# Layer norm, differential attention and a gated quantised feed-forward over eight batches

A Trainium2 kernel in raw Bass, and a series of changes to it. Each change is traced through the code, then its result is given.

The kernel walks through eight batches of 512 tokens, with 32 steps per batch: four head groups of eight steps each. In each step the tensor engine issues scores some steps ahead while steps remain, then the fills that PLAN assigns to that step (projection, feed-forward or output products) into two alternating PSUM banks, then attend for the step. The scalar engine computes exponentials and the high halves of fp16 splits, the vector engine most low halves and the bias sums, and GpSimd the low halves of the values, the normalising factors and the gating. The sync queue issues loads, stores and transposing DMAs, and several buffers are views of one another, such as t2 in v32 and aqT in xres and res. Each engine runs its own queue, and semaphores counted by step, fill or row order the accesses.

## The inputs

The reference program's inputs, by name, type and shape:

~~~text
L0_attn_hidden_states: float32 [8, 512, 512]
L0_attn_Wqkv_w: float32 [4096, 512]
L0_attn_Wqkv_b: float32 [4096]
L0_attn_lambda_q1: float32 [128]
L0_attn_lambda_k1: float32 [128]
L0_attn_lambda_q2: float32 [128]
L0_attn_lambda_k2: float32 [128]
L0_attn_subln_w: float32 [256]
L0_attn_out_w: float32 [512, 2048]
L0_attn_out_b: float32 [512]
L0_ffn_weight: float32 [512, 512]
L0_ffn_bias: float32 [512]
~~~

## The kernel

This version passes the check below. Parts that the changes do not touch are left out, as marked.

~~~python
import math
from collections import namedtuple
from contextlib import ExitStack
import concourse.bass as bass
from concourse import mybir
F32 = mybir.dt.float32
F16 = mybir.dt.float16
BF16 = mybir.dt.bfloat16
I32 = mybir.dt.int32
ALU = mybir.AluOpType
ACT = mybir.ActivationFunctionType
AX = mybir.AxisListType
MAX_REDUCE = bass.bass_isa.ReduceOp.max
P = 128
B, S, HID = 8, 512, 512
NT = S // P
NC = HID // P
G = 4
CH = 4096
D = 128
E = 2 * D
QC, KC, VC = 0, 16, 24
OC = 16
STEPS = 8
NS = G * STEPS
LAYER = 1
LAMBDA_INIT = 0.8 - 0.6 * math.exp(-0.3 * LAYER)
EPS = 1e-5
HID_ROOT = math.sqrt(HID) * 1.001
EXP_MASK = 0x7F800000
X_SCALE = 16.0
ON_SCALE = 2.0 ** 11
SQ_SCALE = 2.0 ** -4 / ON_SCALE
MASKED = -2.0 ** 126
BIG = 2.0 ** 127
AHEAD = 2
PH = 4 - AHEAD
ROUND = (22 << 23) + (1 << 22)
QUANT = 6
QLINKS = 5
W_STEP = 5
X_STEP = 5
FFN_STEP = 10
QUANT_AT = {(s + ds, slot): [(k + a, op) for a, op in ops] for s, k in ((1, 0), (3, 2)) for ds, slot, ops in (
    (0, "maxima", [(0, 0), (0, 1), (0, 2), (0, 3)]),
    (0, "projected", [(0, 4), (0, 5), (1, 0), (1, 1), (1, 2), (1, 3)]),
    (1, "projected", [(1, 4), (1, 5)]))}
NORM_AT = {7: range(NT)}
PROJ_AT = tuple(range(STEPS))
PROJ = [("k", 0), ("k", 1), ("q", 0), ("q", 1), ("q", 2), ("q", 3), ("v", 0), ("v", 1)]
LAST_PIECES = [[(0, 1), (1, 2), (2, 3), (3, 4), (4, 6), (6, 9), (9, 12), (12, 16)], [(0, 16)]]
LAST_STEP = 3 * STEPS - 2
def schedule(has_prev, has_next):
    steps = [[] for _ in range(NS)]
    for g in (1, 2, 3):
        at = (None, PROJ_AT, PROJ_AT[:6] + (7, 8), (0, 1, 1, 2, 3, 3, 4, 5))[g]
        for s, (kind, j) in zip(at, PROJ):
            steps[(g - 1) * STEPS + s].append((kind, g, j))
    for k in range(NT):
        if has_prev:
            steps[2 * k + 1].append(("out", 0, k))
        steps[FFN_STEP + k].append(("ffn", 0, k))
    if has_next:
        last = 3 * STEPS
        for s, (kind, j) in zip(PROJ_AT, PROJ):
            steps[last + s].append((kind, 0, j))
    else:
        pieces = [(k, p) for k in range(NT - 2) for p in range(len(LAST_PIECES[k]))]
        for s, (k, p) in enumerate(pieces):
            steps[LAST_STEP + s].insert(0, ("last", p, k))
    return steps
PROLOGUE = [(kind, 0, j) for kind, j in PROJ]
X_SPLIT = {15: 0, 17: 1, 18: 2, 19: 3}
X_TURN = {21: (0, 1), 22: (2, 3)}
Fill = namedtuple("Fill", "kind g j n hi v ffn gate out bank prev")
def plan():
    n = hi = v = ffn = 0
    used, held, bank = [-1, -1], None, 1
    rows = []
    for b in range(-1, B):
        steps = schedule(b > 0, b < B - 1) if b >= 0 else [PROLOGUE]
        for step in steps:
            row = []
            for kind, g, j in step:
                gate = 4 * b + j
                out = 4 * b + (j if kind == "last" else j - NT)
                bank = held if kind == "last" and g else 1 - (bank if held is None else held)
                row.append(Fill(kind, g, j, n, hi, v, ffn, gate, out, bank, used[bank]))
                if kind == "last":
                    held = bank if LAST_PIECES[j][g][1] < OC else None
                used[bank] = n
                n += 1
                hi += kind in ("q", "k")
                v += kind == "v"
                ffn += kind == "ffn"
            rows.append(row)
    end = []
    for k in (NT - 2, NT - 1):
        bank = 1 - bank
        end.append(Fill("out", 0, k, n, 0, 0, 0, 0, (B - 1) * NT + k, bank, used[bank]))
        used[bank] = n
        n += 1
    return rows[0], rows[1:], end
FIRST, PLAN, END = plan()
assert len(FIRST) % 2 == 0
NSTEPS = B * NS
def place(n):
    return n // NS, n % NS // STEPS, n % STEPS, (n % STEPS // 2 + 1) * P
def fill_of(kind, b, g, j):
    rows = [FIRST, *PLAN]
    lo = max(0, b * NS + 1 - (NS // 4 if g == 0 and kind in ("q", "k", "v") else 0))
    for row in rows[lo:lo + NS + NS // 4]:
        for f in row:
            if (f.kind, f.g, f.j) == (kind, g, j):
                return f.n
    raise KeyError((kind, b, g, j))
WB = 2 * NC * G
OB = OC * HID // 512
SETUP_BANKS = 4
def setup_order():
    order = [("w", n) for n in range(8)]
    i = 0
    for n in range(8, WB):
        order.append(("w", n))
        if n % 3 == 2 and n >= 14:
            order.append(("fill", i))
            i += 1
    return order + [("fill", m) for m in range(i, len(PROLOGUE))] + [("scores", 0)] + [("o", n) for n in range(OB)] \
        + [("ahead", 0)]
def build(nc, x_d, wqkv_d, bqkv_d, lq1_d, lk1_d, lq2_d, lk2_d, sub_d, ow_d, ob_d, fw_d, fb_d, out_d):
# ... lines 131 to 133 left out
    with ctx:
        def sb(name, shape, dt):
            return ctx.enter_context(nc.sbuf_tensor(name, shape, dt))
        def sem(name):
            return ctx.enter_context(nc.semaphore(name))
# ... lines 139 to 145 left out
        qkv16 = qkv[:].bitcast(F16).rearrange("p (u n) -> p u n", u=2)
        qT = [qkv16[:, u, 0:4096].rearrange("p (s c t) -> p s c t", s=2, c=4) for u in range(2)]
        kT = [qkv16[:, u, 4096:6144].rearrange("p (s c t) -> p s c t", s=2, c=2) for u in range(2)]
        vv = [qkv16[:, u, 6144:8192].rearrange("p (s k e) -> p s k e", s=2, k=NT) for u in range(2)]
        xin = sb("xin", [P, NT, HID], F32)
        aq = sb("aq", [P, NT, HID], BF16)
        gate = sb("gate", [P, NT, HID], F32)
        pp = sb("pp", [P, S], F32)
        ph = sb("ph", [P, PH, 2 * S], F16)
        pT = sb("pT", [P, AHEAD, 2 * NT, P], F16)
        on = sb("on", [P, 2, 2, 2, P], F16)
        junk = sb("junk", [P, E], BF16)
        v32 = sb("v32", [P, 2, E], F32)
        res = sb("res", [P, HID], F32)
        xres = sb("xres", [P, HID], F32)
        ident = sb("ident", [P, P], F32)
        mask = sb("mask", [P, S], BF16)
        vbias = sb("vbias", [P, G, E], F32)
        obias = sb("obias", [P, HID], F32)
        fbias = sb("fbias", [P, HID], F32)
        bnat = v32[0:34, 0, 0:P]
        lam4, lam2 = pp, v32[:, 1, :]
        t2 = v32[:].rearrange("p a e -> p (a e)")
        aqT = [t[:].bitcast(BF16)[:, u * HID:(u + 1) * HID].rearrange("p (a t) -> p a t", a=NC)
               for t in (xres, res) for u in range(2)]
        xh = [t[:].bitcast(F16).rearrange("p (s h) -> p s h", s=2) for t in (res, xres)]
        xh += [aq[:, 2 * u:2 * u + 2, :].bitcast(F16) for u in range(2)]
        spare = pT[:, 1, :, :].rearrange("p c t -> p (c t)").bitcast(F32)
        bT = spare[:, 0:34]
        babs, bgrp, bound = [spare[:, 64 + 32 * t:96 + 32 * t].rearrange("p (g c) -> p g c", g=G) for t in range(3)]
        amax = sb("amax", [P, G, 8], F32)
        scl = sb("scl", [P, G, 8], F32)
        bsc = sb("bsc", [P, G, 8], F32)
        ssc = sb("ssc", [P, 16], F32)
        small = sb("small", [P, 64], F32)
        neglam, sigma, cout = small[:, 0:1], small[:, 1:2], small[:, 2:3]
# ... lines 182 to 202 left out
        rstd = sb("rstd", [P, NT, 3], F32)
        am = sb("am", [P, 3, 16], F32)
        ps = ctx.enter_context(nc.psum_tensor("ps", [P, 8, 512], F32))
        fbank = [ps[:, 0, :], ps[:, 1, :]]
        sc_ps = [ps[:, 2:4, :], ps[:, 4:6, :]]
        o_ps = [ps[:, 6, 0:E], ps[:, 7, 0:E]]
        ld_small = sem("ld_small")
        ld_lam = sem("ld_lam")
        ld_bias = sem("ld_bias")
        ld_w = [sem(f"ld_w{n}") for n in range(16)]
        ld_ow = [sem(f"ld_ow{n}") for n in range(8)]
        ld_fw = sem("ld_fw")
        ld_x = sem("ld_x")
# ... lines 216 to 258 left out
        veps = sem("veps")
        rstd_done = sem("rstd_done")
        centred = sem("centred")
        xn_done = sem("xn_done")
        xh_hi = sem("xh_hi")
        xh_lo = sem("xh_lo")
        xT_done = [sem(f"xT_done{k}") for k in range(NT)]
        aT_done = [sem(f"aT_done{k}") for k in range(NT)]
        wT_done = sem("wT_done")
        q_link = sem("q_link")
        step_done = sem("step_done")
        q_added = sem("q_added")
        round_done = sem("round_done")
        q_done = sem("q_done")
        block = ctx.enter_context(nc.Block())
        def wait(eng, s, value):
            if isinstance(value, int) and value <= 0:
                return
            eng.wait_ge(s, value)
        def slot(kind, n):
            t = n if kind == "w" else n + 4
            base = qkv if t < 8 else heads
            return base[:, (t % 8) * 1024:(t % 8 + 1) * 1024].rearrange("p (a n) -> p a n", a=2)
        def setup_bank(m):
            return ps[:, 4 + m % SETUP_BANKS, :]
        def tile_chunk(n):
            g, kind = n // 4, n % 4
            return [KC + 2 * g, QC + 4 * g, QC + 4 * g + 2, VC + 2 * g][kind]
        def chunk_of(kind, g, j):
            return {"q": QC + 4 * g, "k": KC + 2 * g, "v": VC + 2 * g}[kind] + j
        def scol(kind, g, j):
            return {"k": 0, "q": 2, "v": 6}[kind] + (j if kind != "v" else 0)
        def dst(kind, g, j, part):
            return (qT if kind == "q" else kT)[g % 2][:, part, j, :]
        @block.sync
        def _(sp):
            sp.dma_start(bnat[0:32, :], bqkv_d.rearrange("(c p) -> c p", p=P)).then_inc(ld_small, 16)
            sp.dma_start(bnat[32:34, :], sub_d.rearrange("(c p) -> c p", p=P)).then_inc(ld_small, 16)
            def load_w(n):
                c = tile_chunk(n)
                sp.dma_start(slot("w", n), wqkv_d[c * P:(c + 2) * P, :].rearrange("(a p) h -> p a h", p=P))\
                  .then_inc(ld_w[n], 16)
            sp.dma_start(xin[:], x_v[0]).then_inc(ld_x, 16)
            for n, v in enumerate((lq1_d, lk1_d, lq2_d, lk2_d)):
                sp.dma_start(lam4[:, n * D:(n + 1) * D], v.partition_broadcast(P)).then_inc(ld_lam, 16)
# ... lines 304 to 307 left out
            sp.dma_start(obias[:], ob_d.partition_broadcast(P)).then_inc(ld_bias, 16)
            sp.dma_start(fbias[:], fb_d.partition_broadcast(P)).then_inc(ld_bias, 16)
            def transpose_x(n):
                k = n % NT
                sp.wait_ge(xh_lo, n + 1)
                sp.dma_start_transpose(xT[:, :, :, k * P:(k + 1) * P].rearrange("p s a t -> p (s a) t"),
                                       xh[k].rearrange("p s h -> p (s h)")).then_inc(xT_done[k], 16)
            for k in range(NT):
                transpose_x(k)
            for n in range(4, 16):
                load_w(n)
            sp.dma_start(gate[:], fw_d.rearrange("(k p) h -> p k h", p=P)).then_inc(ld_fw, 16)
            for n in range(8):
                sp.wait_ge(su_sq, n // 4 + 2)
                sp.wait_ge(su_pe, 2 * (n + 5))
                nb, half = n // 2, n % 2
                sp.dma_start(slot("o", n), ow_d[nb * P:(nb + 1) * P, half * 1024:(half + 1) * 1024]
                             .rearrange("p (a n) -> p a n", a=2)).then_inc(ld_ow[n], 16)
            def transpose_p(n):
                w = place(n)[3]
                wait(sp, ph_lo, n + 1)
                wait(sp, pv_done, n - AHEAD + 1)
                sp.dma_start_transpose(pT[:, n % AHEAD, 0:2 * w // P, :], ph[:, n % PH, 0:2 * w])\
                  .then_inc(pT_done[n % AHEAD], 16)
            def transpose_o(n):
                b, g, r, _ = place(n)
                i, h = r // 2, r % 2
                wait(sp, on_lo, n + 1)
                if b and g == 0:
                    sp.wait_ge(fill_done, fill_of("out", b, 0, i) + 1)
                c = 4 * g + 2 * h
                sp.dma_start_transpose(oT[:, c:c + 2, :, i * P:(i + 1) * P].rearrange("p c s t -> p (c s) t"),
                                       on[:, h].rearrange("p c s t -> p (c s t)")).then_inc(oT_done[h], 16)
            def residual(b, k):
                sp.dma_start(xres[:], x_v[b, :, k, :]).then_inc(ld_res, 16)
            def store(b, k):
                sp.wait_ge(summed, b * NT + k + 1)
                sp.dma_start(out_v[b, :, k, :], res[:]).then_inc(res_free, 16)
            for n in range(AHEAD - 1):
                transpose_p(n)
            for n in range(NSTEPS):
                b, s = n // NS, n % NS
                if n + AHEAD - 1 < NSTEPS:
                    transpose_p(n + AHEAD - 1)
                if n == NSTEPS - 1:
                    store(b, 0)
                    residual(b, 1)
                if s == X_STEP and b + 1 < B:
                    sp.wait_ge(q_done, b * NT + 2 * NT if b else NT)
                    sp.dma_start(xin[:], x_v[b + 1]).then_inc(ld_x, 16)
                if b == 0 and W_STEP < s <= W_STEP + NT:
                    k = s - W_STEP - 1
                    sp.wait_ge(q_done, NT + k + 1)
                    sp.dma_start_transpose(wffn[:, :, k * P:(k + 1) * P], gate[:, k, :].bitcast(BF16)[:, 0:HID])\
                      .then_inc(wT_done, 16)
                for k in X_TURN.get(s, ()) if b + 1 < B else ():
                    sp.wait_ge(fill_done, fill_of("v", b, G - 1, k // 2) + 1)
                    transpose_x((b + 1) * NT + k)
                if s == 0 and b:
                    sp.wait_ge(xT_done[1], 16 * (b + 1))
                    residual(b - 1, 0)
                if b and s in (3, 5, 7, 9):
                    store(b - 1, (s - 3) // 2)
                    if s < 9:
                        residual(b - 1, (s - 1) // 2)
                if b == B - 1 and s == LAST_STEP:
                    residual(b, 0)
                for k in {FFN_STEP - 1: (0, 1), FFN_STEP: (2, 3)}.get(s, ()):
                    if k == 0:
                        sp.wait_ge(q_done, (b + 1) * NT + (NT if b else 0))
                    if k == 2:
                        sp.wait_ge(res_free, 16 + 16 * b * NT)
                    sp.dma_start_transpose(aqT[k], aq[:, k, :]).then_inc(aT_done[k], 16)
                if b and s < STEPS and s % 2:
                    continue
                if b and 0 < s <= STEPS:
                    transpose_o(n - 2)
                if n:
                    transpose_o(n - 1)
            transpose_o(NSTEPS - 1)
            for k in range(1, NT):
                if k > 1:
                    residual(B - 1, k)
                store(B - 1, k)
            sp.wait_ge(res_free, 16 + 16 * B * NT)
        @block.tensor
        def _(pe):
            mm, tr = nc.tensor.matmul, nc.tensor.transpose
            def split3(out, pairs, start=True, stop=True):
                n = len(pairs)
                for j, ((ah, al), (bh, bl)) in enumerate(pairs):
                    mm(out, ah, bh, start=start and j == 0, stop=False)
                    mm(out, ah, bl, start=False, stop=False)
                    last = mm(out, al, bh, start=False, stop=stop and j == n - 1)
                return last
            def fill(f):
                kind, g, j = f.kind, f.g, f.j
                wait(pe, fill_free, f.prev + 1)
                bank = fbank[f.bank]
                if kind in ("q", "k"):
                    c = chunk_of(kind, g, j)
                    ch = slice(c * P, (c + 1) * P)
                    last = split3(bank, [((wqkv[:, 0, a, ch], wqkv[:, 1, a, ch]), (xT[:, 0, a, :], xT[:, 1, a, :]))
                                         for a in range(NC)])
                elif kind == "v":
                    c = chunk_of(kind, g, 0)
                    ch = slice(c * P, (c + 2) * P)
                    for half in range(2):
                        tok = slice((2 * j + half) * P, (2 * j + half + 1) * P)
                        last = split3(bank[:, half * E:(half + 1) * E],
                                      [((xT[:, 0, a, tok], xT[:, 1, a, tok]), (wqkv[:, 0, a, ch], wqkv[:, 1, a, ch]))
                                       for a in range(NC)])
                elif kind == "ffn":
                    for a in range(NC):
                        last = mm(bank, aqT[j][:, a, :], wffn[:, a, :], start=a == 0, stop=a == NC - 1)
                else:
                    tok = slice(j * P, (j + 1) * P)
                    pairs = [((oT[:, c, 0, tok], oT[:, c, 1, tok]), (wout[:, 0, c, :], wout[:, 1, c, :]))
                             for c in range(OC)]
                    first, end = LAST_PIECES[j][g] if kind == "last" else (0, OC)
                    heads_in = f.out // NT * (G * NT) + j + 1
                    if first < OC - 4:
                        for h in range(2):
                            pe.wait_ge(oT_done[h], 16 * (heads_in + (G - 2) * NT))
                        last = split3(bank, pairs[first:min(end, OC - 4)], start=first == 0, stop=False)
                    if end == OC:
                        for h in range(2):
                            pe.wait_ge(oT_done[h], 16 * (heads_in + (G - 1) * NT))
                        last = split3(bank, pairs[OC - 4:], start=False)
                last.then_inc(fill_done, 1)
            def scores(n):
                b, g, r, w = place(n)
                i, h = r // 2, r % 2
                if r < 2 and n >= 2:
                    pe.wait_ge(fill_free, fill_of("q", b, g, 2 * h + 1) + 1)
                wait(pe, ph_lo, n - 1)
                for m in range(2):
                    q, k = qT[g % 2], kT[g % 2]
                    tok = slice(i * P, w)
                    out = sc_ps[n % 2][:, m, 0:w]
                    qh, ql = q[:, 0, 2 * h + m, tok], q[:, 1, 2 * h + m, tok]
                    mm(out, qh, k[:, 0, m, 0:w], start=True, stop=False)
                    mm(out, qh, k[:, 1, m, 0:w], start=False, stop=False)
                    last = mm(out, ql, k[:, 0, m, 0:w], start=False, stop=True)
                last.then_inc(scores_done, 1)
            def attend(n):
                b, g, r, w = place(n)
                i, u, t = r // 2, n % 2, n % AHEAD
                if r in (0, 4):
                    pe.wait_ge(v_lo, 8 * b + 2 * g + (1 if r == 0 else 2))
                pe.wait_ge(pT_done[t], 16 * (n // AHEAD + 1))
                wait(pe, on_lo, n - 1)
                v = vv[g % 2]
                split3(o_ps[u], [((pT[:, t, k, :], pT[:, t, i + 1 + k, :]), (v[:, 0, k, :], v[:, 1, k, :]))
                                 for k in range(i + 1)]).then_inc(pv_done, 1)
            pe.wait_ge(consts, 10)
            pe.wait_ge(ld_small, 32)
            tr(ps[:, 7, 0:34], bnat, ident[0:34, 0:34]).then_inc(su_bT, 1)
            pe.wait_ge(su_link, 1)
            for kind, n in setup_order():
                if kind == "fill":
                    if n == 0:
                        for k in range(NT):
                            pe.wait_ge(xT_done[k], 16)
                        pe.wait_ge(su_free, 8)
                    fill(FIRST[n])
                    continue
                if kind == "scores":
                    pe.wait_ge(fill_free, len(PROLOGUE) - 4)
                    scores(0)
                    continue
                if kind == "ahead":
                    pe.wait_ge(su_free, WB + OB)
                    pe.wait_ge(fill_free, len(PROLOGUE) - 2)
                    for a in range(1, AHEAD):
                        scores(a)
                    continue
                m = n + (WB if kind == "o" else 0)
                pe.wait_ge((ld_w if kind == "w" else ld_ow)[n // 2], 16)
                wait(pe, su_free, m - (SETUP_BANKS - 1))
                for c in range(4):
                    last = tr(setup_bank(m)[:, c * P:(c + 1) * P], slot(kind, n // 2)[:, n % 2, c * P:(c + 1) * P], ident[:])
                last.then_inc(su_pe, 1)
            for n in range(NSTEPS):
                b, s = n // NS, n % NS
                if n + AHEAD < NSTEPS:
                    scores(n + AHEAD)
                for f in PLAN[n]:
                    if f.kind == "k" and f.g == 0 and f.j == 0:
                        for k in range(NT):
                            pe.wait_ge(xT_done[k], 16 * (b + 2))
                    elif f.kind == "ffn":
                        pe.wait_ge(wT_done, 16 * NT)
                        pe.wait_ge(aT_done[f.j], 16 * (b + 1))
                    fill(f)
                attend(n)
            for f in END:
                fill(f)
        @block.scalar
        def _(act):
            run = nc.scalar.activation
            act.wait_ge(su_req, 1)
            run(lamv[:, 2:4], lamv[:, 0:2], ACT.Exp).then_inc(su_exp, 1)
            def square(n):
                t, a = n // 2, n % 2
                act.wait_ge(ld_w[t], 16)
                c, col = tile_chunk(t) + a, 2 * (t % 4) + a
                ins = run(wqkv[:, 0, :, c * P:(c + 1) * P], slot("w", t)[:, a, :].rearrange("p (a n) -> p a n", a=NC),
                          ACT.Square, accum_out=amax[:, t // 4, col:col + 1])
                if n % 8 == 7:
                    ins.then_inc(su_sq, 1)
            def w_high(n):
                t, a = n // 2, n % 2
                act.wait_ge(su_scale, t // 4 + 1)
                act.wait_ge(su_pe, n + 1)
                c, col = tile_chunk(t) + a, 2 * (t % 4) + a
                run(wqkv[:, 0, :, c * P:(c + 1) * P], setup_bank(n).rearrange("p (a n) -> p a n", a=NC),
                    ACT.Copy, scale=scl[:, t // 4, col:col + 1]).then_inc(su_hi, 1)
            def o_square(t):
                act.wait_ge(ld_ow[t], 16)
                nb, c0 = t // 2, t % 2 * 8
                ins = run(wout[:, 0, c0:c0 + 8, nb * P:(nb + 1) * P],
                          slot("o", t).rearrange("p a (c n) -> p (a c) n", n=P), ACT.Square,
                          accum_out=oamax[:, t:t + 1])
                if t == 7:
                    ins.then_inc(su_sq, 1)
# ... lines 534 to 542 left out
            def fill(f):
                kind, g, j, n = f.kind, f.g, f.j, f.n
                bank = fbank[f.bank]
                if kind in ("q", "k"):
                    act.wait_ge(fill_done, n + 1)
                    run(dst(kind, g, j, 0), bank, ACT.Identity, bias=bsc[:, g, scol(kind, g, j):scol(kind, g, j) + 1])\
                        .then_inc(fill_hi, 1)
                elif kind == "v":
                    act.wait_ge(fill_free, n + 1)
                    run(vv[g % 2][:, 0, 2 * j:2 * j + 2, :], v32[:], ACT.Copy).then_inc(v_hi, 1)
                elif kind == "ffn":
                    act.wait_ge(fill_free, n + 1)
                    wait(act, gate_done, f.gate)
                    wait(act, v_lo, f.v)
                    run(t2, gate[:, j, :], ACT.Tanh, scale=0.5).then_inc(tanh_done, 1)
            def exps(n):
                u, w = n % 2, place(n)[3]
                wait(act, eps_done, n - 5)
                for a, m in enumerate((1, 0)):
                    act.wait_ge(max_done, 2 * n + a + 1)
                    sc = sc_ps[u][:, m, 0:w]
                    if m == 0:
                        wait(act, comb_done, n)
                    run(sc if m else pp[:, 0:w], sc, ACT.Exp, bias=ebias[:, u, m:m + 1], scale=-1.0,
                        accum_out=psum_l[:, n % 6, m:m + 1]).then_inc(exp_done, 1)
            def p_hi(n):
                u, w = n % 2, place(n)[3]
                act.wait_ge(comb_done, n + 1)
                if n >= PH:
                    act.wait_ge(pT_done[(n - PH) % AHEAD], 16 * ((n - PH) // AHEAD + 1))
                run(ph[:, n % PH, 0:w], sc_ps[u][:, 1, 0:w], ACT.Copy, scale=sigma).then_inc(ph_hi, 1)
            def square_o(n):
                act.wait_ge(pv_done, n + 1)
                run(junk[:], o_ps[n % 2], ACT.Square, scale=SQ_SCALE, accum_out=sumsq[:, n % 2:n % 2 + 1])\
                    .then_inc(sq_done, 1)
            def normalised(n):
                h = n % 2
                act.wait_ge(norm_done, n + 1)
                wait(act, oT_done[h], 16 * (n // 2))
                run(on[:, h, :, 0, :], o_ps[h].rearrange("p (c t) -> p c t", c=2), ACT.Copy,
                    scale=norm[:, n % 6, 1:2]).then_inc(on_hi, 1)
            def x_hi(n):
                act.wait_ge(xn_done, n + 1)
                if n % NT == 0 and n:
                    act.wait_ge(res_free, 16 + 16 * (n - NT))
                    act.wait_ge(q_done, 2 * NT)
                run(xh[n % NT][:, 0, :], xin[:, n % NT, :], ACT.Copy, scale=X_SCALE).then_inc(xh_hi, 1)
            for n in range(4):
                square(n)
            for k in range(NT):
                x_hi(k)
            for n in range(4, 8):
                square(n)
# ... lines 596 to 613 left out
            def layer_norm(k, n):
                act.wait_ge(centred, n + 1)
                run(xin[:, k, :], xin[:, k, :], ACT.Identity, scale=rstd[:, n % NT, 1:2], bias=rstd[:, n % NT, 2:3])\
                    .then_inc(xn_done, 1)
# ... lines 618 to 639 left out
        def _(dve):
            ts, tt, stt = nc.vector.tensor_scalar, nc.vector.tensor_tensor, nc.vector.scalar_tensor_tensor
            links = [0]
            def link(ins):
                links[0] += 1
                ins.then_inc(su_link, 1)
                dve.wait_ge(su_link, links[0])
            def power_scale(out, value, power, done=None):
                link(ts(value, value, 2.0 ** -30, None, ALU.max))
                link(ts(value.bitcast(I32), value.bitcast(I32), EXP_MASK, None, ALU.bitwise_and))
                last = ts(out.bitcast(I32), value.bitcast(I32), -1.0, float((254 + power) << 23), ALU.mult, ALU.add)
                if done is not None:
                    last.then_inc(done, 1)
                    last = nc.vector.memset(apart, 0.0)
                link(last)
            def quantise(op, src, q1, q2, out, n):
                def blk(v):
                    return v.rearrange("p (a n) -> p a n", n=32)
                def wide(v):
                    return v.unsqueeze(2).broadcast_to([P, 16, 32])
# ... lines 660 to 707 left out
            def w_low(n):
                t, a = n // 2, n % 2
                dve.wait_ge(su_hi, n + 1)
                c, col = tile_chunk(t) + a, 2 * (t % 4) + a
                stt(out=wqkv[:, 1, :, c * P:(c + 1) * P], in0=setup_bank(n).rearrange("p (a n) -> p a n", a=NC),
                    scalar=scl[:, t // 4, col:col + 1], in1=wqkv[:, 0, :, c * P:(c + 1) * P],
                    op0=ALU.mult, op1=ALU.subtract).then_inc(su_free, 1)
            def o_bound():
                dve.wait_ge(su_sq, G + 1)
                nc.vector.tensor_reduce(out=otmp[:, 1:2], in_=bT[:, 32:34], axis=AX.X, op=ALU.max,
                                        apply_absolute_value=True)
                nc.vector.tensor_reduce(out=otmp[:, 0:1], in_=oamax[:, 0:8], axis=AX.X, op=ALU.max).then_inc(su_req, 1)
            def o_scales():
                dve.wait_ge(su_red, G + 1)
                link(tt(otmp[:, 4:5], otmp[:, 2:3], otmp[:, 3:4], ALU.mult))
                power_scale(otmp[:, 5:6], otmp[:, 4:5], 14)
                ts(subs, bT[:, 32:34], otmp[:, 5:6], 1.0 - LAMBDA_INIT, ALU.mult, ALU.mult).then_inc(su_scale, 1)
                link(nc.vector.reciprocal(otmp[:, 6:7], otmp[:, 5:6]))
                ts(obias[:], obias[:], 0.5, None, ALU.mult)
                link(ts(cout, otmp[:, 6:7], 0.5 / ON_SCALE, None, ALU.mult))
# ... lines 728 to 744 left out
            def lambdas():
                dve.wait_ge(su_exp, 1)
                link(tt(lamv[:, 4:5], lamv[:, 2:3], lamv[:, 3:4], ALU.subtract))
                link(ts(lamv[:, 5:6], lamv[:, 4:5], LAMBDA_INIT, None, ALU.add))
                link(ts(neglam, lamv[:, 5:6], -1.0, None, ALU.mult))
                link(tt(lamv[:, 6:7], lamv[:, 5:6], neglam, ALU.max))
                link(ts(lamv[:, 7:8], lamv[:, 6:7], float(S), 1.0, ALU.mult, ALU.add))
                power_scale(sigma, lamv[:, 7:8], 14)
            def layer_norm(k, n, loaded):
                wait(dve, xn_done, n - NT + 1)
                if k == 0:
                    wait(dve, ld_x, loaded)
                nc.vector.bn_stats(stats[:, n % NT, :], xin[:, k, :]).then_inc(stat1, 1)
                wait(dve, stat1, n + 1)
                nc.vector.memset(apart, 0.0)
                nc.vector.bn_aggr(mv[:, n % NT, :], stats[:, n % NT, :]).then_inc(stat2, 1)
            def quantise_x(b, k, op):
                if (k, op) == (0, 0):
                    wait(dve, v_lo, STEPS * b + 2)
                    wait(dve, gate_done, b * NT)
                quantise(op, xin[:, k, :], t2 if b else res[:], xin[:, k, :], aq[:, k, :], b * NT + k + (NT if b else 0))
            def quantise_w(k, op):
                if (k, op) == (0, 0):
                    dve.wait_ge(ld_fw, 16)
                quantise(op, gate[:, k, :], res[:], xres[:], gate[:, k, :].bitcast(BF16)[:, 0:HID], NT + k)
            def fill(f):
                kind, g, j, n = f.kind, f.g, f.j, f.n
                bank = fbank[f.bank]
                if kind in ("q", "k"):
                    dve.wait_ge(fill_hi, f.hi + 1)
                    c = scol(kind, g, j)
                    stt(out=dst(kind, g, j, 1), in0=bank, scalar=bsc[:, g, c:c + 1], in1=dst(kind, g, j, 0),
                        op0=ALU.add, op1=ALU.subtract).then_inc(fill_free, 1)
                elif kind == "v":
                    dve.wait_ge(fill_done, n + 1)
                    wait(dve, v_lo, f.v)
                    wait(dve, gate_done, f.ffn)
                    tt(v32[:], bank.rearrange("p (a e) -> p a e", a=2),
                       vbias[:, g, :].unsqueeze(1).broadcast_to([P, 2, E]), ALU.add).then_inc(fill_free, 1)
                elif kind == "ffn":
                    dve.wait_ge(fill_done, n + 1)
                    wait(dve, gated, f.gate - NT + 1)
                    tt(gate[:, j, :], bank, fbias[:], ALU.add).then_inc(fill_free, 1)
                elif kind == "last" and LAST_PIECES[j][g][1] < OC:
                    dve.wait_ge(fill_done, n + 1)
                    nc.vector.memset(apart, 0.0).then_inc(fill_free, 1)
                else:
                    dve.wait_ge(fill_done, n + 1)
                    dve.wait_ge(res_free, 16 * (f.out + 1))
                    stt(out=res[:], in0=bank, scalar=cout, in1=obias[:], op0=ALU.mult, op1=ALU.add)\
                        .then_inc(fill_free, 1)
            def maxima(n, m):
                b, g, r, w = place(n)
                u = n % 2
                dve.wait_ge(scores_done, n + 1)
                c = 4 * g + 2 * (r % 2) + m
                sc = sc_ps[u][:, m, 0:w]
                nc.vector.tensor_tensor_reduce(sc, sc, mask[:, S - w:S], ssc[:, c:c + 1], BIG, ALU.add, ALU.min,
                                               ebias[:, u, m:m + 1]).then_inc(max_done, 1)
            def combine(n):
                u, w = n % 2, place(n)[3]
                dve.wait_ge(coef_done, n + 1)
                stt(out=sc_ps[u][:, 1, 0:w], in0=sc_ps[u][:, 1, 0:w], scalar=coef[:, u:u + 1], in1=pp[:, 0:w],
                    op0=ALU.mult, op1=ALU.add).then_inc(comb_done, 1)
            def p_lo(n):
                u, w = n % 2, place(n)[3]
                dve.wait_ge(ph_hi, n + 1)
                stt(out=ph[:, n % PH, w:2 * w], in0=sc_ps[u][:, 1, 0:w], scalar=sigma, in1=ph[:, n % PH, 0:w],
                    op0=ALU.mult, op1=ALU.subtract).then_inc(ph_lo, 1)
            def normalised_lo(n):
                h = n % 2
                dve.wait_ge(on_hi, n + 1)
                stt(out=on[:, h, :, 1, :], in0=o_ps[h].rearrange("p (c t) -> p c t", c=2),
                    scalar=norm[:, n % 6, 1:2], in1=on[:, h, :, 0, :], op0=ALU.mult, op1=ALU.subtract)\
                    .then_inc(on_lo, 1)
# ... lines 820 to 822 left out
                    lambdas()
                dve.wait_ge(rstd_done, k + 1)
                ts(xin[:, k, :], xin[:, k, :], mv[:, k, 0:1], rstd[:, k, 1:2], ALU.subtract, ALU.mult)\
                    .then_inc(xn_done, 1)
            def x_lo(n):
                dve.wait_ge(xh_hi, n + 1)
                stt(out=xh[n % NT][:, 1, :], in0=xin[:, n % NT, :], scalar=X_SCALE, in1=xh[n % NT][:, 0, :],
                    op0=ALU.mult, op1=ALU.subtract).then_inc(xh_lo, 1)
            for k in range(NT):
                x_lo(k)
            dve.wait_ge(ld_bias, 48)
            dve.wait_ge(res_free, 16)
            for kind, n in setup_order():
                if kind == "fill":
# ... lines 837 to 888 left out
            normalised_lo(NSTEPS - 1)
            for f in END:
                fill(f)
        @block.gpsimd
        def _(pool):
            pt = nc.gpsimd.tensor_tensor
            for m in (ident, mask):
                nc.gpsimd.memset(m[:], 0.0).then_inc(consts, 1)
            pool.wait_ge(consts, 2)
            for m in (ident,):
                nc.gpsimd.affine_select(out=m[:], in_=m[:], compare_op=ALU.not_equal, fill=1.0, base=0,
                                        pattern=[[-1, P]], channel_multiplier=1).then_inc(consts, 1)
            nc.gpsimd.affine_select(out=mask[:, S - P:S], in_=mask[:, S - P:S], compare_op=ALU.is_ge, fill=MASKED,
                                    base=0, pattern=[[-1, P]], channel_multiplier=1).then_inc(consts, 1)
            for v, value in ((eps, EPS), (minushalf, -0.5), (half, 0.5), (root_hid, HID_ROOT), (one, 1.0), (minusone, -1.0)):
                nc.gpsimd.memset(v, value).then_inc(consts, 1)
            nc.gpsimd.memset(res[:], 0.0).then_inc(res_free, 16)
            pool.wait_ge(consts, 10)
            def round_off(src, q1, q2, n):
                wait(pool, step_done, n + 1)
                pt(q2, src, q1, ALU.add).then_inc(q_added, 1)
                wait(pool, q_added, n + 1)
                pt(q2, q2, q1, ALU.subtract).then_inc(round_done, 1)
            def root(n):
                m, r = mv[:, n % NT, :], rstd[:, n % NT, :]
                wait(pool, stat2, n + 1)
                pt(r[:, 0:1], m[:, 1:2], eps, ALU.add).then_inc(veps, 1)
                wait(pool, veps, n + 1)
                pt(r[:, 1:2], r[:, 0:1], minushalf, ALU.pow).then_inc(rstd_done, 1)
                wait(pool, rstd_done, n + 1)
                nc.gpsimd.tensor_scalar(r[:, 2:3], m[:, 0:1], r[:, 1:2], minusone, ALU.mult, ALU.mult).then_inc(centred, 1)
            links = [0]
            def link(ins):
                links[0] += 1
                ins.then_inc(su_pool, 1)
                pool.wait_ge(su_pool, links[0])
            def bounds(g):
                b = bound[:, g, :]
# ... lines 927 to 937 left out
            def round_x(b, k):
                round_off(xin[:, k, :], t2 if b else res[:], xin[:, k, :], b * NT + k + (NT if b else 0))
            def v_low(g, j, nv):
                pool.wait_ge(v_hi, nv + 1)
                pt(vv[g % 2][:, 1, 2 * j:2 * j + 2, :], v32[:], vv[g % 2][:, 0, 2 * j:2 * j + 2, :],
                   ALU.subtract).then_inc(v_lo, 1)
            v_low(0, 0, 0)
            pool.wait_ge(su_req, 2)
            link(pt(otmp[:, 0:1], otmp[:, 0:1], half, ALU.pow))
            nc.gpsimd.partition_all_reduce(otmp[:, 2:4], otmp[:, 0:2], P, MAX_REDUCE).then_inc(su_red, 1)
            v_low(0, 1, 1)
            def gating(f):
                pool.wait_ge(tanh_done, f.gate + 1)
                pt(t2, t2, one.broadcast_to([P, HID]), ALU.add).then_inc(tanh_one, 1)
                pool.wait_ge(tanh_one, f.gate + 1)
                pt(gate[:, f.j, :], t2, gate[:, f.j, :], ALU.mult).then_inc(gate_done, 1)
            def finish(f):
                pool.wait_ge(fill_free, f.n + 1)
                pt(res[:], res[:], gate[:, f.j, :], ALU.mult).then_inc(gated, 1)
                pool.wait_ge(gated, f.out + 1)
                pool.wait_ge(ld_res, (f.out + 1) * 16)
                pt(res[:], res[:], xres[:], ALU.add).then_inc(summed, 1)
            def eps_of(n):
                g = place(n)[1]
                l1, l2, nr = psum_l[:, n % 6, 0:1], psum_l[:, n % 6, 1:2], norm[:, n % 6, :]
                pool.wait_ge(exp_done, 2 * n + 2)
                pt(recip[:], l2, minusone, ALU.pow).then_inc(recip_done, 1)
                pool.wait_ge(recip_done, n + 1)
                nc.gpsimd.tensor_scalar(coef[:, n % 2:n % 2 + 1], recip[:], l1, neglam, ALU.mult, ALU.mult)\
                  .then_inc(coef_done, 1)
                wait(pool, on_lo, n - 5)
                nc.gpsimd.tensor_scalar(nr[:, 0:1], l1, l1, eg[:, g:g + 1], ALU.mult, ALU.mult).then_inc(eps_done, 1)
            def norm_of(n):
                nr = norm[:, n % 6, :]
                pool.wait_ge(sq_done, n + 1)
                pool.wait_ge(eps_done, n + 1)
                pt(var[:], nr[:, 0:1], sumsq[:, n % 2:n % 2 + 1], ALU.add).then_inc(var_done, 1)
                pool.wait_ge(var_done, n + 1)
                pt(nr[:, 1:2], var[:], minushalf, ALU.pow).then_inc(norm_done, 1)
            for n in range(AHEAD):
                eps_of(n)
# ... lines 979 to 1004 left out
_INS = ["L0_attn_hidden_states", "L0_attn_Wqkv_w", "L0_attn_Wqkv_b", "L0_attn_lambda_q1", "L0_attn_lambda_k1",
        "L0_attn_lambda_q2", "L0_attn_lambda_k2", "L0_attn_subln_w", "L0_attn_out_w", "L0_attn_out_b",
        "L0_ffn_weight", "L0_ffn_bias"]
def kernel(**inputs):
# ... lines 1009 to 1014 left out
    for name in _INS:
        a = _np.ascontiguousarray(inputs[name])
        arrays[f"in_{name}"] = a
        args.append(nc.dram_tensor(f"in_{name}", a.shape, _mybir.dt.from_np(a.dtype), kind="ExternalInput").ap())
    args.append(nc.dram_tensor("out_x", (B, S, HID), F32, kind="ExternalOutput").ap())
# ... lines 1020 to 1023 left out
~~~

## The check

Each version is built for the chip and then run in the instruction-level simulator with its race detector on. The run must end, and the outputs must be finite and agree with the reference within bounds. A version can fail by a data race (a PSUM bank conflict among them), a semaphore race, a deadlock, NaN or inf, wrong values, a read of memory that it has not written, or a refusal by the build. The simulator fills memory that was never written with NaN and refuses most reads of bytes that still belong to an earlier tile.

## Change 1, to the kernel above

~~~diff
--- before.py
+++ after.py
@@ -46,14 +46,14 @@
     (0, "projected", [(0, 4), (0, 5), (1, 0), (1, 1), (1, 2), (1, 3)]),
     (1, "projected", [(1, 4), (1, 5)]))}
 NORM_AT = {7: range(NT)}
-PROJ_AT = tuple(range(STEPS))
+PROJ_AT = range(STEPS)
 PROJ = [("k", 0), ("k", 1), ("q", 0), ("q", 1), ("q", 2), ("q", 3), ("v", 0), ("v", 1)]
 LAST_PIECES = [[(0, 1), (1, 2), (2, 3), (3, 4), (4, 6), (6, 9), (9, 12), (12, 16)], [(0, 16)]]
 LAST_STEP = 3 * STEPS - 2
 def schedule(has_prev, has_next):
     steps = [[] for _ in range(NS)]
     for g in (1, 2, 3):
-        at = (None, PROJ_AT, PROJ_AT[:6] + (7, 8), (0, 1, 1, 2, 3, 3, 4, 5))[g]
+        at = PROJ_AT if g < 3 else (0, 0, 1, 1, 2, 3, 3, 4)
         for s, (kind, j) in zip(at, PROJ):
             steps[(g - 1) * STEPS + s].append((kind, g, j))
     for k in range(NT):
@@ -70,8 +70,8 @@
             steps[LAST_STEP + s].insert(0, ("last", p, k))
     return steps
 PROLOGUE = [(kind, 0, j) for kind, j in PROJ]
-X_SPLIT = {15: 0, 17: 1, 18: 2, 19: 3}
-X_TURN = {21: (0, 1), 22: (2, 3)}
+X_SPLIT = {16: 0, 18: 1, 21: 2, 22: 3}
+X_TURN = {21: (0, 1), 22: (2,), 23: (3,)}
 Fill = namedtuple("Fill", "kind g j n hi v ffn gate out bank prev")
 def plan():
     n = hi = v = ffn = 0
@@ -169,7 +169,6 @@
         aqT = [t[:].bitcast(BF16)[:, u * HID:(u + 1) * HID].rearrange("p (a t) -> p a t", a=NC)
                for t in (xres, res) for u in range(2)]
         xh = [t[:].bitcast(F16).rearrange("p (s h) -> p s h", s=2) for t in (res, xres)]
-        xh += [aq[:, 2 * u:2 * u + 2, :].bitcast(F16) for u in range(2)]
         spare = pT[:, 1, :, :].rearrange("p c t -> p (c t)").bitcast(F32)
         bT = spare[:, 0:34]
         babs, bgrp, bound = [spare[:, 64 + 32 * t:96 + 32 * t].rearrange("p (g c) -> p g c", g=G) for t in range(3)]
@@ -262,8 +261,8 @@
         xn_done = sem("xn_done")
         xh_hi = sem("xh_hi")
         xh_lo = sem("xh_lo")
-        xT_done = [sem(f"xT_done{k}") for k in range(NT)]
-        aT_done = [sem(f"aT_done{k}") for k in range(NT)]
+        xT_done = [sem(f"xT_done{u}") for u in range(2)]
+        aT_done = [sem(f"aT_done{u}") for u in range(2)]
         wT_done = sem("wT_done")
         q_link = sem("q_link")
         step_done = sem("step_done")
@@ -311,7 +310,7 @@
                 k = n % NT
                 sp.wait_ge(xh_lo, n + 1)
                 sp.dma_start_transpose(xT[:, :, :, k * P:(k + 1) * P].rearrange("p s a t -> p (s a) t"),
-                                       xh[k].rearrange("p s h -> p (s h)")).then_inc(xT_done[k], 16)
+                                       xh[n % 2].rearrange("p s h -> p (s h)")).then_inc(xT_done[n % 2], 16)
             for k in range(NT):
                 transpose_x(k)
             for n in range(4, 16):
@@ -361,10 +360,12 @@
                     sp.dma_start_transpose(wffn[:, :, k * P:(k + 1) * P], gate[:, k, :].bitcast(BF16)[:, 0:HID])\
                       .then_inc(wT_done, 16)
                 for k in X_TURN.get(s, ()) if b + 1 < B else ():
-                    sp.wait_ge(fill_done, fill_of("v", b, G - 1, k // 2) + 1)
+                    if k == 0:
+                        sp.wait_ge(fill_done, fill_of("v", b, G - 1, 1) + 1)
                     transpose_x((b + 1) * NT + k)
                 if s == 0 and b:
-                    sp.wait_ge(xT_done[1], 16 * (b + 1))
+                    for u in range(2):
+                        sp.wait_ge(xT_done[u], 16 * (b + 1) * NT // 2)
                     residual(b - 1, 0)
                 if b and s in (3, 5, 7, 9):
                     store(b - 1, (s - 3) // 2)
@@ -377,7 +378,7 @@
                         sp.wait_ge(q_done, (b + 1) * NT + (NT if b else 0))
                     if k == 2:
                         sp.wait_ge(res_free, 16 + 16 * b * NT)
-                    sp.dma_start_transpose(aqT[k], aq[:, k, :]).then_inc(aT_done[k], 16)
+                    sp.dma_start_transpose(aqT[k], aq[:, k, :]).then_inc(aT_done[k % 2], 16)
                 if b and s < STEPS and s % 2:
                     continue
                 if b and 0 < s <= STEPS:
@@ -467,8 +468,8 @@
             for kind, n in setup_order():
                 if kind == "fill":
                     if n == 0:
-                        for k in range(NT):
-                            pe.wait_ge(xT_done[k], 16)
+                        for u in range(2):
+                            pe.wait_ge(xT_done[u], 16 * NT // 2)
                         pe.wait_ge(su_free, 8)
                     fill(FIRST[n])
                     continue
@@ -494,11 +495,11 @@
                     scores(n + AHEAD)
                 for f in PLAN[n]:
                     if f.kind == "k" and f.g == 0 and f.j == 0:
-                        for k in range(NT):
-                            pe.wait_ge(xT_done[k], 16 * (b + 2))
+                        for u in range(2):
+                            pe.wait_ge(xT_done[u], 16 * (b + 2) * NT // 2)
                     elif f.kind == "ffn":
                         pe.wait_ge(wT_done, 16 * NT)
-                        pe.wait_ge(aT_done[f.j], 16 * (b + 1))
+                        pe.wait_ge(aT_done[f.j % 2], 16 * (f.gate // 2 + 1))
                     fill(f)
                 attend(n)
             for f in END:
@@ -583,10 +584,12 @@
                     scale=norm[:, n % 6, 1:2]).then_inc(on_hi, 1)
             def x_hi(n):
                 act.wait_ge(xn_done, n + 1)
+                if n >= 2:
+                    act.wait_ge(xT_done[n % 2], 16 * (n // 2))
                 if n % NT == 0 and n:
                     act.wait_ge(res_free, 16 + 16 * (n - NT))
                     act.wait_ge(q_done, 2 * NT)
-                run(xh[n % NT][:, 0, :], xin[:, n % NT, :], ACT.Copy, scale=X_SCALE).then_inc(xh_hi, 1)
+                run(xh[n % 2][:, 0, :], xin[:, n % NT, :], ACT.Copy, scale=X_SCALE).then_inc(xh_hi, 1)
             for n in range(4):
                 square(n)
             for k in range(NT):
@@ -826,7 +829,7 @@
                     .then_inc(xn_done, 1)
             def x_lo(n):
                 dve.wait_ge(xh_hi, n + 1)
-                stt(out=xh[n % NT][:, 1, :], in0=xin[:, n % NT, :], scalar=X_SCALE, in1=xh[n % NT][:, 0, :],
+                stt(out=xh[n % 2][:, 1, :], in0=xin[:, n % NT, :], scalar=X_SCALE, in1=xh[n % 2][:, 0, :],
                     op0=ALU.mult, op1=ALU.subtract).then_inc(xh_lo, 1)
             for k in range(NT):
                 x_lo(k)
~~~

The change splits the next batch's activations through two xh buffers in res and xres, counts xT_done and aT_done by parity, and moves several projection, X_SPLIT and X_TURN steps. Two things are to be checked: whether each aT_done value that the tensor engine awaits proves that aqT[f.j] itself has landed, and whether x_hi's wait on xT_done can always be met by a transpose_x that the sync queue reaches.

`.then_inc(aT_done[k % 2], 16)` puts rows 0 and 2 on aT_done[0]. The sync queue issues row 0 in step 9 and row 2 in step 10. In batch 0 the tensor engine's ffn fill of row 0, in step 10, waits for 16 * (0 // 2 + 1) = 16. Between its two issues the sync queue waits for on_lo 9, ph_lo 12, pv_done 10 and res_free 16. The first three rest on attend(8), scores(11) and attend(9), all issued before step 10's fills, and res_free 16 dates from setup.

So both transposes can be in flight at the wait for 16. The Trainium skill's page "DMA: Bandwidth & Descriptors" states that engines finish independently and that two DMAs sharing a semaphore can fill each other's count. Row 2's increments can complete the 16 while part of aqT[0] is unwritten.

x_hi(n) awaits 16 * (n // 2), which transpose_x(n - 2) supplies after xh_lo n - 1 and, for row 0, a group 3 fill. transpose_x(n) follows x_hi(n) through xh_lo, so xT_done is ordered. The race is on aT_done[0].

Verdict: it fails with a semaphore race.

Result: the version failed with a semaphore race.

~~~text
SemaphoreRace: SP (I-177) increments semaphore 182:aT_done0 from 16 to 32 and is not ordered after PE (I-2458)'s wait for it >= 16, which can be met by SP (I-169) (incremented it to 16) and also by this update: on hardware the wait may pass after either.
~~~

## Change 2, to the kernel above

~~~diff
--- before.py
+++ after.py
@@ -33,7 +33,7 @@
 SQ_SCALE = 2.0 ** -4 / ON_SCALE
 MASKED = -2.0 ** 126
 BIG = 2.0 ** 127
-AHEAD = 2
+AHEAD = 3
 PH = 4 - AHEAD
 ROUND = (22 << 23) + (1 << 22)
 QUANT = 6
@@ -46,14 +46,14 @@
     (0, "projected", [(0, 4), (0, 5), (1, 0), (1, 1), (1, 2), (1, 3)]),
     (1, "projected", [(1, 4), (1, 5)]))}
 NORM_AT = {7: range(NT)}
-PROJ_AT = tuple(range(STEPS))
+PROJ_AT = (0, 0, 1, 2, 3, 4, 6, 7)
 PROJ = [("k", 0), ("k", 1), ("q", 0), ("q", 1), ("q", 2), ("q", 3), ("v", 0), ("v", 1)]
 LAST_PIECES = [[(0, 1), (1, 2), (2, 3), (3, 4), (4, 6), (6, 9), (9, 12), (12, 16)], [(0, 16)]]
 LAST_STEP = 3 * STEPS - 2
 def schedule(has_prev, has_next):
     steps = [[] for _ in range(NS)]
     for g in (1, 2, 3):
-        at = (None, PROJ_AT, PROJ_AT[:6] + (7, 8), (0, 1, 1, 2, 3, 3, 4, 5))[g]
+        at = PROJ_AT if g < 3 else (0, 0, 1, 1, 2, 3, 3, 4)
         for s, (kind, j) in zip(at, PROJ):
             steps[(g - 1) * STEPS + s].append((kind, g, j))
     for k in range(NT):
@@ -70,8 +70,8 @@
             steps[LAST_STEP + s].insert(0, ("last", p, k))
     return steps
 PROLOGUE = [(kind, 0, j) for kind, j in PROJ]
-X_SPLIT = {15: 0, 17: 1, 18: 2, 19: 3}
-X_TURN = {21: (0, 1), 22: (2, 3)}
+X_SPLIT = {16: 0, 18: 1, 21: 2, 22: 3}
+X_TURN = {21: (0, 1), 22: (2,), 23: (3,)}
 Fill = namedtuple("Fill", "kind g j n hi v ffn gate out bank prev")
 def plan():
     n = hi = v = ffn = 0
@@ -169,7 +169,6 @@
         aqT = [t[:].bitcast(BF16)[:, u * HID:(u + 1) * HID].rearrange("p (a t) -> p a t", a=NC)
                for t in (xres, res) for u in range(2)]
         xh = [t[:].bitcast(F16).rearrange("p (s h) -> p s h", s=2) for t in (res, xres)]
-        xh += [aq[:, 2 * u:2 * u + 2, :].bitcast(F16) for u in range(2)]
         spare = pT[:, 1, :, :].rearrange("p c t -> p (c t)").bitcast(F32)
         bT = spare[:, 0:34]
         babs, bgrp, bound = [spare[:, 64 + 32 * t:96 + 32 * t].rearrange("p (g c) -> p g c", g=G) for t in range(3)]
@@ -262,8 +261,8 @@
         xn_done = sem("xn_done")
         xh_hi = sem("xh_hi")
         xh_lo = sem("xh_lo")
-        xT_done = [sem(f"xT_done{k}") for k in range(NT)]
-        aT_done = [sem(f"aT_done{k}") for k in range(NT)]
+        xT_done = [sem(f"xT_done{u}") for u in range(2)]
+        aT_done = [sem(f"aT_done{u}") for u in range(2)]
         wT_done = sem("wT_done")
         q_link = sem("q_link")
         step_done = sem("step_done")
@@ -311,7 +310,7 @@
                 k = n % NT
                 sp.wait_ge(xh_lo, n + 1)
                 sp.dma_start_transpose(xT[:, :, :, k * P:(k + 1) * P].rearrange("p s a t -> p (s a) t"),
-                                       xh[k].rearrange("p s h -> p (s h)")).then_inc(xT_done[k], 16)
+                                       xh[n % 2].rearrange("p s h -> p (s h)")).then_inc(xT_done[n % 2], 16)
             for k in range(NT):
                 transpose_x(k)
             for n in range(4, 16):
@@ -361,10 +360,12 @@
                     sp.dma_start_transpose(wffn[:, :, k * P:(k + 1) * P], gate[:, k, :].bitcast(BF16)[:, 0:HID])\
                       .then_inc(wT_done, 16)
                 for k in X_TURN.get(s, ()) if b + 1 < B else ():
-                    sp.wait_ge(fill_done, fill_of("v", b, G - 1, k // 2) + 1)
+                    if k == 0:
+                        sp.wait_ge(fill_done, fill_of("v", b, G - 1, 1) + 1)
                     transpose_x((b + 1) * NT + k)
                 if s == 0 and b:
-                    sp.wait_ge(xT_done[1], 16 * (b + 1))
+                    for u in range(2):
+                        sp.wait_ge(xT_done[u], 16 * (b + 1) * NT // 2)
                     residual(b - 1, 0)
                 if b and s in (3, 5, 7, 9):
                     store(b - 1, (s - 3) // 2)
@@ -377,7 +378,7 @@
                         sp.wait_ge(q_done, (b + 1) * NT + (NT if b else 0))
                     if k == 2:
                         sp.wait_ge(res_free, 16 + 16 * b * NT)
-                    sp.dma_start_transpose(aqT[k], aq[:, k, :]).then_inc(aT_done[k], 16)
+                    sp.dma_start_transpose(aqT[k], aq[:, k, :]).then_inc(aT_done[k % 2], 16)
                 if b and s < STEPS and s % 2:
                     continue
                 if b and 0 < s <= STEPS:
@@ -467,8 +468,8 @@
             for kind, n in setup_order():
                 if kind == "fill":
                     if n == 0:
-                        for k in range(NT):
-                            pe.wait_ge(xT_done[k], 16)
+                        for u in range(2):
+                            pe.wait_ge(xT_done[u], 16 * NT // 2)
                         pe.wait_ge(su_free, 8)
                     fill(FIRST[n])
                     continue
@@ -494,11 +495,11 @@
                     scores(n + AHEAD)
                 for f in PLAN[n]:
                     if f.kind == "k" and f.g == 0 and f.j == 0:
-                        for k in range(NT):
-                            pe.wait_ge(xT_done[k], 16 * (b + 2))
+                        for u in range(2):
+                            pe.wait_ge(xT_done[u], 16 * (b + 2) * NT // 2)
                     elif f.kind == "ffn":
                         pe.wait_ge(wT_done, 16 * NT)
-                        pe.wait_ge(aT_done[f.j], 16 * (b + 1))
+                        pe.wait_ge(aT_done[f.j % 2], 16 * (f.gate // 2 + 1))
                     fill(f)
                 attend(n)
             for f in END:
@@ -583,10 +584,12 @@
                     scale=norm[:, n % 6, 1:2]).then_inc(on_hi, 1)
             def x_hi(n):
                 act.wait_ge(xn_done, n + 1)
+                if n >= 2:
+                    act.wait_ge(xT_done[n % 2], 16 * (n // 2))
                 if n % NT == 0 and n:
                     act.wait_ge(res_free, 16 + 16 * (n - NT))
                     act.wait_ge(q_done, 2 * NT)
-                run(xh[n % NT][:, 0, :], xin[:, n % NT, :], ACT.Copy, scale=X_SCALE).then_inc(xh_hi, 1)
+                run(xh[n % 2][:, 0, :], xin[:, n % NT, :], ACT.Copy, scale=X_SCALE).then_inc(xh_hi, 1)
             for n in range(4):
                 square(n)
             for k in range(NT):
@@ -826,7 +829,7 @@
                     .then_inc(xn_done, 1)
             def x_lo(n):
                 dve.wait_ge(xh_hi, n + 1)
-                stt(out=xh[n % NT][:, 1, :], in0=xin[:, n % NT, :], scalar=X_SCALE, in1=xh[n % NT][:, 0, :],
+                stt(out=xh[n % 2][:, 1, :], in0=xin[:, n % NT, :], scalar=X_SCALE, in1=xh[n % 2][:, 0, :],
                     op0=ALU.mult, op1=ALU.subtract).then_inc(xh_lo, 1)
             for k in range(NT):
                 x_lo(k)
~~~

The change raises AHEAD to 3, leaving one ph slot, reduces xh to two buffers with xT_done and aT_done counted by parity, and moves projection, X_SPLIT and X_TURN steps. Two things are to be checked: whether x_hi, transpose_x and transpose_p can each proceed without waiting on one another in a cycle, and whether each awaited aT_done value identifies the transpose that filled aqT[f.j].

x_hi(n) awaits 16 * (n // 2) on xT_done[n % 2], the count left by transpose_x(n - 2), and transpose_x(n) awaits xh_lo n + 1, which follows x_hi(n). With PH = 1, p_hi(n) awaits the pT_done count of transpose_p(n - 1), and transpose_p(n) awaits ph_lo n + 1 and pv_done n - 2. Both chains lead back to smaller indices, so these waits close no circle among themselves.

aT_done[0] receives 16 from aqT[0], issued in step 9, and 16 from aqT[2], issued in step 10. In batch 0 the tensor engine awaits 16 before the row 0 ffn fill of step 10. Between the two issues the sync queue awaits on_lo 9, ph_lo 13, pv_done 10 and res_free 16. These rest on attend(8), scores(12), attend(9) and setup, and the tensor engine issues all three before step 10's fills.

Row 2's transpose can therefore be in flight at that wait. The Trainium skill's page "DMA: Bandwidth & Descriptors" says a DMA's 16 increments come from separately finishing engines. Those of row 2 can make up the 16 while aqT[0] is incomplete, so aT_done[0] is raced.

Verdict: it fails with a semaphore race.

Result: the version failed with a semaphore race.

~~~text
SemaphoreRace: SP (I-179) increments semaphore 183:aT_done0 from 16 to 32 and is not ordered after PE (I-2477)'s wait for it >= 16, which can be met by SP (I-171) (incremented it to 16) and also by this update: on hardware the wait may pass after either.
~~~

## Change 3, to the kernel above

~~~diff
--- before.py
+++ after.py
@@ -46,14 +46,14 @@
     (0, "projected", [(0, 4), (0, 5), (1, 0), (1, 1), (1, 2), (1, 3)]),
     (1, "projected", [(1, 4), (1, 5)]))}
 NORM_AT = {7: range(NT)}
-PROJ_AT = tuple(range(STEPS))
+PROJ_AT = range(STEPS)
 PROJ = [("k", 0), ("k", 1), ("q", 0), ("q", 1), ("q", 2), ("q", 3), ("v", 0), ("v", 1)]
 LAST_PIECES = [[(0, 1), (1, 2), (2, 3), (3, 4), (4, 6), (6, 9), (9, 12), (12, 16)], [(0, 16)]]
 LAST_STEP = 3 * STEPS - 2
 def schedule(has_prev, has_next):
     steps = [[] for _ in range(NS)]
     for g in (1, 2, 3):
-        at = (None, PROJ_AT, PROJ_AT[:6] + (7, 8), (0, 1, 1, 2, 3, 3, 4, 5))[g]
+        at = PROJ_AT if g < 3 else (0, 0, 1, 1, 2, 3, 3, 4)
         for s, (kind, j) in zip(at, PROJ):
             steps[(g - 1) * STEPS + s].append((kind, g, j))
     for k in range(NT):
~~~

The change makes PROJ_AT a range, gives group 2 the same projection steps as group 1, and starts several of group 3's fills one step earlier. Two things are to be checked: whether v32 is free of the ffn gating's t2 when group 2's value fills write it, and whether qT[1], kT[1] and vv[1] are no longer read for group 1 when group 3's fills overwrite them.

Group 2's value fills now stand in steps 14 and 15, after the ffn fills of steps 10 to 13. Before writing v32 the vector engine executes `wait(dve, gate_done, f.ffn)`, and f.ffn counts the ffn fills earlier in the plan: 4 in batch 0. gating raises gate_done with its multiply, the last reader of t2 there. `wait(dve, v_lo, f.v)` likewise covers the earlier value fills. Both counts name only earlier fills, so the waits look back in plan order, and v32 is free at the write.

Group 3's fills take steps 16, 16, 17, 17, 18, 19, 19 and 20. Group 1's last scores, scores(15), is issued in iteration 13, and attend(15) ends iteration 15. The scalar engine writes qT[1] and kT[1] after fill_done, and vv[1] after fill_free, which itself follows fill_done. That increment sits on a matmul issued after attend(15). The Trainium skill's page "TensorE: Matmul & The Clock Gate" states that matmuls complete in program order, so every group 1 read has ended before the first overwrite.

Verdict: it passes the check.

Result: the version passed the check.

## Change 4, to the kernel above

~~~diff
--- before.py
+++ after.py
@@ -316,6 +316,8 @@
                 transpose_x(k)
             for n in range(4, 16):
                 load_w(n)
+            for k in range(NT):
+                sp.wait_ge(xT_done[k], 16)
             sp.dma_start(gate[:], fw_d.rearrange("(k p) h -> p k h", p=P)).then_inc(ld_fw, 16)
             for n in range(8):
                 sp.wait_ge(su_sq, n // 4 + 2)
@@ -364,7 +366,6 @@
                     sp.wait_ge(fill_done, fill_of("v", b, G - 1, k // 2) + 1)
                     transpose_x((b + 1) * NT + k)
                 if s == 0 and b:
-                    sp.wait_ge(xT_done[1], 16 * (b + 1))
                     residual(b - 1, 0)
                 if b and s in (3, 5, 7, 9):
                     store(b - 1, (s - 3) // 2)
~~~

The change makes the sync queue wait for all four xT_done semaphores before the setup load of gate, and drops its wait on xT_done[1] before residual(b - 1, 0). Two things are to be checked: whether the transpose reading xh[1] is ordered before the residual load overwrites xres, and whether the added setup waits can be met without any load that the sync queue issues after them.

xh[1] is a view of xres. For batch b, transpose_x(4b + 1) is issued in step 21 of batch b - 1, and residual(b - 1, 0) in iteration 32b. That iteration opens with transpose_p(32b + 1), which waits for pv_done (32b + 1) - 2 + 1 = 32b, the completion of attend(32b - 1). The tensor engine issues that attend after step 24 of batch b - 1, where the first group 0 key fill waits for 16 * (b + 1) on each xT_done[k]. One transpose per batch raises xT_done[1] by 16, so this count means the transpose of xh[1] is complete before the residual load is issued.

In setup the four transpose_x calls stand above load_w(4) to load_w(15), each behind its own xh_lo wait. When the sync queue reaches the added loop, all four DMAs have been issued with their sources already written, and an issued DMA waits on no semaphore. Each raises its own xT_done[k] to 16. The queue holds back only the gate load and what follows it, none of which those transposes read, so the waits are met.

Verdict: it passes the check.

Result: the version passed the check.

## Change 5, on top of change 4

~~~diff
--- before.py
+++ after.py
@@ -34,13 +34,13 @@
 MASKED = -2.0 ** 126
 BIG = 2.0 ** 127
 AHEAD = 2
-PH = 4 - AHEAD
+PH = 2
 ROUND = (22 << 23) + (1 << 22)
 QUANT = 6
 QLINKS = 5
 W_STEP = 5
 X_STEP = 5
-FFN_STEP = 10
+FFN_STEP = 22
 QUANT_AT = {(s + ds, slot): [(k + a, op) for a, op in ops] for s, k in ((1, 0), (3, 2)) for ds, slot, ops in (
     (0, "maxima", [(0, 0), (0, 1), (0, 2), (0, 3)]),
     (0, "projected", [(0, 4), (0, 5), (1, 0), (1, 1), (1, 2), (1, 3)]),
@@ -53,7 +53,7 @@
 def schedule(has_prev, has_next):
     steps = [[] for _ in range(NS)]
     for g in (1, 2, 3):
-        at = (None, PROJ_AT, PROJ_AT[:6] + (7, 8), (0, 1, 1, 2, 3, 3, 4, 5))[g]
+        at = (None, PROJ_AT, PROJ_AT, (0, 1, 1, 2, 3, 3, 4, 5))[g]
         for s, (kind, j) in zip(at, PROJ):
             steps[(g - 1) * STEPS + s].append((kind, g, j))
     for k in range(NT):
@@ -70,7 +70,7 @@
             steps[LAST_STEP + s].insert(0, ("last", p, k))
     return steps
 PROLOGUE = [(kind, 0, j) for kind, j in PROJ]
-X_SPLIT = {15: 0, 17: 1, 18: 2, 19: 3}
+X_SPLIT = {14: 0, 16: 1, 18: 2, 19: 3}
 X_TURN = {21: (0, 1), 22: (2, 3)}
 Fill = namedtuple("Fill", "kind g j n hi v ffn gate out bank prev")
 def plan():
@@ -154,11 +154,9 @@
         ph = sb("ph", [P, PH, 2 * S], F16)
         pT = sb("pT", [P, AHEAD, 2 * NT, P], F16)
         on = sb("on", [P, 2, 2, 2, P], F16)
-        junk = sb("junk", [P, E], BF16)
         v32 = sb("v32", [P, 2, E], F32)
         res = sb("res", [P, HID], F32)
         xres = sb("xres", [P, HID], F32)
-        ident = sb("ident", [P, P], F32)
         mask = sb("mask", [P, S], BF16)
         vbias = sb("vbias", [P, G, E], F32)
         obias = sb("obias", [P, HID], F32)
@@ -168,10 +166,10 @@
         t2 = v32[:].rearrange("p a e -> p (a e)")
         aqT = [t[:].bitcast(BF16)[:, u * HID:(u + 1) * HID].rearrange("p (a t) -> p a t", a=NC)
                for t in (xres, res) for u in range(2)]
-        xh = [t[:].bitcast(F16).rearrange("p (s h) -> p s h", s=2) for t in (res, xres)]
-        xh += [aq[:, 2 * u:2 * u + 2, :].bitcast(F16) for u in range(2)]
+        xh = [gate[:, k, :].bitcast(F16).rearrange("p (s h) -> p s h", s=2) for k in range(NT)]
         spare = pT[:, 1, :, :].rearrange("p c t -> p (c t)").bitcast(F32)
         bT = spare[:, 0:34]
+        ident = spare[:, 256:384]
         babs, bgrp, bound = [spare[:, 64 + 32 * t:96 + 32 * t].rearrange("p (g c) -> p g c", g=G) for t in range(3)]
         amax = sb("amax", [P, G, 8], F32)
         scl = sb("scl", [P, G, 8], F32)
@@ -206,6 +204,7 @@
         fbank = [ps[:, 0, :], ps[:, 1, :]]
         sc_ps = [ps[:, 2:4, :], ps[:, 4:6, :]]
         o_ps = [ps[:, 6, 0:E], ps[:, 7, 0:E]]
+        junk = [ps[:, 6, E:2 * E], ps[:, 7, E:2 * E]]
         ld_small = sem("ld_small")
         ld_lam = sem("ld_lam")
         ld_bias = sem("ld_bias")
@@ -371,9 +370,10 @@
                     store(b - 1, (s - 3) // 2)
                     if s < 9:
                         residual(b - 1, (s - 1) // 2)
-                if b == B - 1 and s == LAST_STEP:
+                if b == B - 1 and s == FFN_STEP + 3:
+                    sp.wait_ge(fill_done, fill_of("ffn", b, 0, 1) + 1)
                     residual(b, 0)
-                for k in {FFN_STEP - 1: (0, 1), FFN_STEP: (2, 3)}.get(s, ()):
+                for k in {10: (0, 1), 11: (2, 3)}.get(s, ()):
                     if k == 0:
                         sp.wait_ge(q_done, (b + 1) * NT + (NT if b else 0))
                     if k == 2:
@@ -487,7 +487,7 @@
                 pe.wait_ge((ld_w if kind == "w" else ld_ow)[n // 2], 16)
                 wait(pe, su_free, m - (SETUP_BANKS - 1))
                 for c in range(4):
-                    last = tr(setup_bank(m)[:, c * P:(c + 1) * P], slot(kind, n // 2)[:, n % 2, c * P:(c + 1) * P], ident[:])
+                    last = tr(setup_bank(m)[:, c * P:(c + 1) * P], slot(kind, n // 2)[:, n % 2, c * P:(c + 1) * P], ident)
                 last.then_inc(su_pe, 1)
             for n in range(NSTEPS):
                 b, s = n // NS, n % NS
@@ -574,7 +574,7 @@
                 run(ph[:, n % PH, 0:w], sc_ps[u][:, 1, 0:w], ACT.Copy, scale=sigma).then_inc(ph_hi, 1)
             def square_o(n):
                 act.wait_ge(pv_done, n + 1)
-                run(junk[:], o_ps[n % 2], ACT.Square, scale=SQ_SCALE, accum_out=sumsq[:, n % 2:n % 2 + 1])\
+                run(junk[n % 2], o_ps[n % 2], ACT.Square, scale=SQ_SCALE, accum_out=sumsq[:, n % 2:n % 2 + 1])\
                     .then_inc(sq_done, 1)
             def normalised(n):
                 h = n % 2
@@ -586,7 +586,7 @@
                 act.wait_ge(xn_done, n + 1)
                 if n % NT == 0 and n:
                     act.wait_ge(res_free, 16 + 16 * (n - NT))
-                    act.wait_ge(q_done, 2 * NT)
+                    act.wait_ge(wT_done, 16 * NT)
                 run(xh[n % NT][:, 0, :], xin[:, n % NT, :], ACT.Copy, scale=X_SCALE).then_inc(xh_hi, 1)
             for n in range(4):
                 square(n)
@@ -785,6 +785,8 @@
                 elif kind == "ffn":
                     dve.wait_ge(fill_done, n + 1)
                     wait(dve, gated, f.gate - NT + 1)
+                    if f.gate // NT + 1 < B:
+                        dve.wait_ge(xT_done[j], 16 * (f.gate // NT + 2))
                     tt(gate[:, j, :], bank, fbias[:], ALU.add).then_inc(fill_free, 1)
                 elif kind == "last" and LAST_PIECES[j][g][1] < OC:
                     dve.wait_ge(fill_done, n + 1)
@@ -804,6 +806,11 @@
                                                ebias[:, u, m:m + 1]).then_inc(max_done, 1)
             def combine(n):
                 u, w = n % 2, place(n)[3]
+                l1, l2 = psum_l[:, n % 6, 0:1], psum_l[:, n % 6, 1:2]
+                dve.wait_ge(exp_done, 2 * n + 2)
+                nc.vector.reciprocal(recip[:], l2).then_inc(recip_done, 1)
+                dve.wait_ge(recip_done, n + 1)
+                ts(coef[:, u:u + 1], l1, recip[:], neglam, ALU.mult, ALU.mult).then_inc(coef_done, 1)
                 dve.wait_ge(coef_done, n + 1)
                 stt(out=sc_ps[u][:, 1, 0:w], in0=sc_ps[u][:, 1, 0:w], scalar=coef[:, u:u + 1], in1=pp[:, 0:w],
                     op0=ALU.mult, op1=ALU.add).then_inc(comb_done, 1)
~~~

The change moves the ffn fills to steps 22 to 25, places xh in gate, ident in spare and junk in PSUM, shifts some projection and split steps, and computes coef inside combine. Two things are to be checked: whether gate[:, k] keeps its xh contents until transpose_x has read them, and whether recip, coef, recip_done and coef_done each have one ordered producer per step.

After setup, x_hi writes gate[:, k] only after, for the first row of a batch, res_free 16 + 16 * (n - NT). That counts the stores of all batches before the one being run, whose finish read gate before them. For that row it also awaits wT_done 64, so the weight has been turned. The ffn fill then overwrites gate[:, j] after `dve.wait_ge(xT_done[j], 16 * (f.gate // NT + 2))`, the count of the next batch's transpose of row j. So gate[:, k] keeps its halves until they are read.

combine(n) now waits for exp_done 2n + 2, writes recip with nc.vector.reciprocal and raises recip_done. eps_of(n) on GpSimd still waits for the same 2n + 2, writes recip with `pt(recip[:], l2, minusone, ALU.pow)`, raises recip_done and reads recip in its tensor_scalar. At n = 0 both start from exp_done 2, and the vector write awaits nothing from that GpSimd read: a data race on recip.

coef and coef_done are doubled too: after step 0 coef_done stands at 2, which already satisfies step 1's wait. recip comes first because both engines write it before coef.

Verdict: it fails with a data race.

Result: the version failed with a data race.

~~~text
RaceCondition: Single-core race (core 0)
WRITE(recip) without proper synchronization with prior op READ(recip) which is Pool instruction #60, but this WRITE is only synchronized with Pool instructions through #56.
Prior Instruction I-22523 :  PL TensorScalarPtr wait:S[recip_done]>=1 out=[dt.float32@coef_set:[[2, 128], [1, 1]]] in=[dt.float32@recip_set:[[1, 128], [1, 1]], dt.float32@psum_l_set:[[12, 128], [1, 1]], dt.float32@small_set:[[64, 128], [1, 1]]] op0=AluOpType.mult reverse0=False op1=AluOpType.mult reverse1=False apply_transpose=False is_tensor_scalar_addr=False is_scalar_tensor_tensor=False is_tensor_tensor_scan=False negate_second_output=False  update:S[coef_done]++1
[cut]
~~~
